# Merged first-layer aggregate buffer with a vector-engine join, thinner tensor-engine waits, and retuned step scheduling constants

A Trainium2 kernel in raw Bass, reviewed for correctness before it was run.

## The reference

~~~python
import numpy as np
import jax
import jax.numpy as jnp
def _softmax(x, axis=-1):
    return jax.nn.softmax(x, axis=axis)
def _gelu(x):
    return jax.nn.gelu(x, approximate=True)
def _silu(x):
    return jax.nn.silu(x)
def _sigmoid(x):
    return jax.nn.sigmoid(x)
def _layernorm(x, axis=-1, eps=1e-05):
    m = jnp.mean(x, axis=axis, keepdims=True)
    v = jnp.var(x, axis=axis, keepdims=True)
    return (x - m) / jnp.sqrt(v + eps)
def _scatter_add(tgt, idx, src, axis=0):
    return tgt.at[idx].add(src)
def _segment_sum(src, seg, n):
    return jax.ops.segment_sum(src, seg, n)
kernel_name = 'mk_adj_resnorm_d2_adj_r2_2effc1'
def setup_inputs(seed: int=0):
    np.random.seed(seed)
    _w = jnp.asarray
    def _rec_inputs():
        import jax
        import jax.numpy as jnp
        _gk = jax.random.key(seed)
        x = -0.000929 + 1 * jax.random.normal(jax.random.fold_in(_gk, 1), (8192, 64), jnp.float32)
        _w = (1.0 + jnp.arange(8192, dtype=jnp.float32)) ** (-0.5)
        _w = _w / _w.mean()
        _pij = jnp.clip(0.00195312 * _w[:, None] * _w[None, :], 0.0, 1.0)
        _a = jax.random.uniform(jax.random.fold_in(_gk, 2), (8192, 8192)) < _pij
        _a = jnp.logical_or(_a, jnp.eye(8192, dtype=bool))
        _af = _a.astype(jnp.float32)
        _af = _af * jax.random.uniform(jax.random.fold_in(_gk, 3), (8192, 8192), jnp.float32, 0.05, 1)
        adj = _af
        return (x, adj)
    x, adj = _rec_inputs()
    def _L0_gnn_setup():
        import jax, jax.numpy as jnp
        import numpy as np
        P_DROP = 0.1
        key = jax.random.key(seed)
        k1, k2, k3 = jax.random.split(key, 3)
        N, D = (8192, 64)
        x = jax.random.normal(k1, (N, D), dtype=jnp.float32)
        adj = jax.random.uniform(k2, (N, N), dtype=jnp.float32)
        u = jax.random.uniform(k3, (N, D), dtype=jnp.float32)
        return {'x': x, 'adj': adj, 'u': u}
    _L0_gnn_all = _L0_gnn_setup()
    _L0_gnn_in = {k: v for k, v in _L0_gnn_all.items() if k in ('u',)}
    del _L0_gnn_all
    def _L1_gnn_setup():
        import jax, jax.numpy as jnp
        import numpy as np
        N, D_IN, D_OUT = (8192, 64, 64)
        AVG_DEG = 32.0
        L2_EPS = 1e-12
        key = jax.random.key(seed)
        kx, ka, kw, kb = jax.random.split(key, 4)
        X = jax.random.normal(kx, (N, D_IN), dtype=jnp.float32)
        adj = (jax.random.uniform(ka, (N, N)) < AVG_DEG / N).astype(jnp.float32)
        bound = 1.0 / np.sqrt(2 * D_IN)
        W = jax.random.uniform(kw, (2 * D_IN, D_OUT), dtype=jnp.float32, minval=-bound, maxval=bound)
        b = jax.random.uniform(kb, (D_OUT,), dtype=jnp.float32, minval=-bound, maxval=bound)
        return {'X': X, 'adj': adj, 'W': W, 'b': b}
    _L1_gnn_all = _L1_gnn_setup()
    _L1_gnn_in = {k: v for k, v in _L1_gnn_all.items() if k in ('W', 'b')}
    del _L1_gnn_all
    return {'x': x, 'adj': adj, 'L0_gnn_u': _L0_gnn_in['u'], 'L1_gnn_W': _L1_gnn_in['W'], 'L1_gnn_b': _L1_gnn_in['b']}
def reference(x, adj, L0_gnn_u, L1_gnn_W, L1_gnn_b):
    import jax
    import jax.numpy as jnp
    def _L0_gnn_ref(x, adj, u):
        import jax, jax.numpy as jnp
        import numpy as np
        P_DROP = 0.1
        keep = (u >= P_DROP).astype(x.dtype)
        x_drop = x * keep / (1.0 - P_DROP)
        return jnp.matmul(adj, x_drop)
    def _L1_gnn_ref(X, adj, W, b):
        import jax, jax.numpy as jnp
        import numpy as np
        N, D_IN, D_OUT = (8192, 64, 64)
        AVG_DEG = 32.0
        L2_EPS = 1e-12
        deg = jnp.clip(jnp.sum(adj, axis=1, keepdims=True) + 1.0, 1.0, None)
        h_neigh = (adj @ X + X) / deg
        concat = jnp.concatenate([X, h_neigh], axis=1)
        z = concat @ W + b
        out = jax.nn.relu(z)
        norm = jnp.linalg.norm(out, axis=1, keepdims=True)
        return out / jnp.maximum(norm, L2_EPS)
    x = _layernorm(x + _L0_gnn_ref(x, adj, L0_gnn_u), axis=-1)
    x = _layernorm(x + _L1_gnn_ref(x, adj, L1_gnn_W, L1_gnn_b), axis=-1)
    return x
_drawn_inputs = setup_inputs
def setup_inputs(seed=0):
    import zlib
    import numpy as np
    out = dict(_drawn_inputs(seed))
    spreads = {}
    factors = {'L1_gnn_b': 3.594}
    for name, (base, spread) in spreads.items():
        noise = np.random.default_rng([zlib.crc32(name.encode()), seed]).standard_normal(out[name].shape)
        drawn = base * np.exp(spread * noise) if base else spread * noise
        out[name] = jnp.asarray(drawn.astype(out[name].dtype))
    for name, factor in factors.items():
        out[name] = (out[name] * factor).astype(out[name].dtype)
    return out
~~~

## The kernel before

This version passed the check below.

~~~python
from collections import namedtuple
from contextlib import ExitStack
import concourse.bass as bass
from concourse import mybir
N, D, P = 8192, 64, 128
BLK = 512
TPB = BLK // P
NB = N // BLK
P_DROP = 0.1
LN_EPS = 1e-5
L2_EPS = 1e-12
SLOTS = 18
KEPT = 12
DEFER = 12
AHEAD = 5
EARLY = 2
CHUNKS = 4
STAGE = 4
Use = namedtuple("Use", "i j slot loads")
def keep_in_sbuf():
    def stay(i, j):
        return range(i, j + 1 if j < DEFER else NB)
    kept, live = set(), [0] * NB
    for i, j in sorted(((i, j) for i in range(NB) for j in range(i, NB)), key=lambda b: (len(stay(*b)), b)):
        if all(live[s] < KEPT for s in stay(i, j)):
            kept.add((i, j))
            for s in stay(i, j):
                live[s] += 1
    return kept
def spread(*lists):
    at = [((n + 0.5) / len(ls), m, x) for m, ls in enumerate(lists) for n, x in enumerate(ls)]
    return [x for _, _, x in sorted(at, key=lambda e: e[:2])]
def step_events(k):
    if k == 0:
        return [("U", j) for j in range(NB)]
    kept = keep_in_sbuf()
    wide = [("U", j) for j in range(k, NB) if (k, j) not in kept]
    band = [("U", j) for j in range(k, NB) if (k, j) in kept]
    low = [("L", j) for j in range(k - 1)]
    pairs = [("C", m, k - 1) for m in range((k + 1) // 2)][::-1] if k - 1 < DEFER else []
    if pairs and k % 2:
        pairs[0] = ("CU",) + pairs[0][1:] + ((band or wide).pop()[1],)
    free = spread(wide, low)
    head, rest = free[:AHEAD], free[AHEAD:]
    hot = [p for p in pairs if all(b in kept or b[0] == k for b in blocks_of(k, p))]
    cold = [p for p in pairs if p not in hot]
    return head + hot[:1] + spread(rest, cold, hot[1:]) + spread(band, [("L", k - 1)])
def closing_order():
    return [NB // 2 - 2, NB // 2 - 1] + list(range(NB // 2 - 3, -1, -1))
def blocks_of(k, ev):
    if ev[0] in "UL":
        return [(k, ev[1])]
    rows = [i for i in (2 * ev[1], 2 * ev[1] + 1) if i <= ev[2]]
    return [(i, ev[2]) for i in rows] + ([(k, ev[3])] if ev[0] == "CU" else [])
def closing_groups(m):
    return [[(i, j) for i in (2 * m, 2 * m + 1) if i <= j] for j in range(max(DEFER, 2 * m), NB)]
def plan():
    kept = keep_in_sbuf()
    groups = [blocks_of(k, ev) for k in range(NB) for ev in step_events(k)]
    groups += [g for m in closing_order() for g in closing_groups(m)]
    order = [b for g in groups for b in g]
    last = {b: n for n, b in enumerate(order)}
    free_at, sums_at, loads_in = [0] * SLOTS, [0] * SLOTS, [0] * SLOTS
    held, uses, loads, sums, met = {}, [], [], 0, set()
    for group in groups:
        begin = len(uses)
        for b in group:
            if b not in held:
                slot = min((s for s in range(SLOTS) if free_at[s] is not None and free_at[s] <= begin),
                           key=lambda s: (free_at[s], s))
                loads.append((b[0], b[1], slot, free_at[slot], sums_at[slot]))
                loads_in[slot] += 1
                free_at[slot] = None
                sums_at[slot] = 0
                held[b] = slot
            slot = held[b]
            if b not in met:
                met.add(b)
                sums += 1
                sums_at[slot] = sums
            uses.append(Use(b[0], b[1], slot, loads_in[slot]))
        for n, b in enumerate(group):
            if begin + n == last[b] or b not in kept:
                free_at[held.pop(b)] = begin + n + 1
    return uses, loads
def graph_layers_kernel(nc: bass.Bass, x: bass.AP, adj: bass.AP, u: bass.AP, w: bass.AP, b: bass.AP, out: bass.AP):
    fp32 = mybir.dt.float32
    ALU = mybir.AluOpType
    ACT = mybir.ActivationFunctionType
    AX = mybir.AxisListType
    PAIRS = NB // 2
    PT = 2 * TPB
    CT = N // P // CHUNKS
    uses, loads = plan()
    events = [step_events(k) for k in range(NB)]
    order = closing_order()
    step_end, group_end, n = [], [], 0
    for k in range(NB):
        for ev in events[k]:
            n += len(blocks_of(k, ev))
            if ev[0] in ("C", "CU"):
                group_end.append(n)
            if ev[0] != "C":
                end = n
        step_end.append(end)
    for m in order:
        n += sum(len(g) for g in closing_groups(m))
        group_end.append(n)
    with ExitStack() as ctx:
        def sb(name, shape):
            return ctx.enter_context(nc.sbuf_tensor(name, shape, fp32))
        def sem(name):
            return ctx.enter_context(nc.semaphore(name))
        adj_slots = sb("adj_slots", [P, SLOTS, TPB, BLK])
        feats = sb("feats", [P, N // P, 2 * D])
        agg2 = sb("agg2", [P, PAIRS, BLK])
        sums = sb("sums", [P, 2 * BLK])
        sums_folded = sb("sums_folded", [P, BLK])
        agg_up = sb("agg_up", [P, BLK])
        agg_low = sb("agg_low", [D, BLK])
        work = sb("work", [P, TPB, D])
        squares = sb("squares", [P, TPB, D])
        stat = sb("stat", [P, 8, PT])
        rdeg = sb("rdeg", [P, N // P])
        ident = sb("ident", [P, P])
        ident_two = sb("ident_two", [P, D])
        ones = sb("ones", [P, 1])
        w_par = sb("w_par", [P, 2, 2 * D])
        bias = sb("bias", [P, D])
        psum = ctx.enter_context(nc.psum_tensor("psum", [P, 8, BLK], fp32))
        UP = [psum[:, 0, :], psum[:, 2, :]]
        LOW = [psum[:, 1, :], psum[:, 3, :]]
        COL = [psum[:, 4, :], psum[:, 5, :]]
        NAT = psum[:, 6, :]
        X1T = psum[:, 7, :]
        operands = sums[:, :].rearrange("p (r n) -> p r n", r=2)
        rows_work, rows_squares, *results = [feats[:, n * PT:(n + 1) * PT, 0:D] for n in range(4)]
        x_stage = adj_slots[:, SLOTS - STAGE:SLOTS - STAGE // 2].rearrange("p s t n -> p (s t n)")
        u_stage = adj_slots[:, SLOTS - STAGE // 2:].rearrange("p s t n -> p (s t n)")
        slot_loaded = [sem(f"slot_loaded{s}") for s in range(SLOTS)]
        xu_loaded = [sem(f"xu_loaded{c}") for c in range(CHUNKS)]
        const_loaded = sem("const_loaded")
        masked = sem("masked")
        xd_ready = sem("xd_ready")
        consts_made = sem("consts_made")
        block_used = sem("block_used")
        summed = sem("summed")
        folded = sem("folded")
        up_out = sem("up_out")
        low_out = sem("low_out")
        nat_done = sem("nat_done")
        nat_read = sem("nat_read")
        ln_var = sem("ln_var")
        ln_std = sem("ln_std")
        x1_ready = sem("x1_ready")
        col_out = sem("col_out")
        x1t_done = sem("x1t_done")
        x1t_out = sem("x1t_out")
        z_done = sem("z_done")
        z_read = sem("z_read")
        agg_ready = sem("agg_ready")
        sq_ready = sem("sq_ready")
        norm_ready = sem("norm_ready")
        result_ready = sem("result_ready")
        stored = [sem(f"stored{q}") for q in range(2)]
        made = sem("made")
        dve_did = sem("dve_did")
        block = ctx.enter_context(nc.Block())
        @block.sync
        def _(sp):
            def load_xu(c):
                part = slice(c * CT * D, (c + 1) * CT * D)
                sp.dma_start(x_stage[:, part], x[:, part]).then_inc(xu_loaded[c], 16)
                sp.dma_start(u_stage[:, part], u[:, part]).then_inc(xu_loaded[c], 16)
            load_xu(0)
            staged = True
            for n, (i, j, slot, used, added) in enumerate(loads):
                if staged and slot >= SLOTS - STAGE:
                    sp.wait_ge(xd_ready, 2 * CHUNKS)
                    staged = False
                if used:
                    sp.wait_ge(block_used, used)
                if added:
                    sp.wait_ge(summed, added)
                sp.dma_start(adj_slots[:, slot], adj[i, j]).then_inc(slot_loaded[slot], 16)
                if n in (2, 4, 6):
                    load_xu(n // 2)
                if n == 8:
                    for par in range(2):
                        own, agg = (1 - par) * D, par * D
                        sp.wait_ge(consts_made, 1)
                        sp.dma_start(w_par[agg:agg + D, par, 0:D], w[D:2 * D, :]).then_inc(const_loaded, 16)
                        sp.dma_start(w_par[own:own + D, par, 0:D], w[D:2 * D, :]).then_inc(const_loaded, 16)
                        sp.dma_start(w_par[own:own + D, par, D:2 * D], w[0:D, :]).then_inc(const_loaded, 16)
                    sp.dma_start(bias[:, :], b.partition_broadcast(P)).then_inc(const_loaded, 16)
        @block.gpsimd
        def _(pool):
            nc.gpsimd.memset(ident[:, :], 0.0).then_inc(made, 1)
            nc.gpsimd.memset(w_par[:, :, :], 0.0).then_inc(made, 1)
            nc.gpsimd.memset(ones[:, :], 1.0).then_inc(made, 1)
            nc.gpsimd.memset(agg2[0:D, 0, :], 0.0).then_inc(made, 1)
            pool.wait_ge(made, 4)
            nc.gpsimd.affine_select(out=ident[:, :], in_=ident[:, :], compare_op=ALU.not_equal, fill=1.0,
                                    base=0, pattern=[[-1, P]], channel_multiplier=1).then_inc(made, 1)
            pool.wait_ge(made, 5)
            nc.gpsimd.tensor_tensor(ident_two[:, :], ident[:, 0:D], ident[:, D:2 * D],
                                    ALU.add).then_inc(consts_made, 1)
        @block.scalar
        def _(act):
            for c in range(CHUNKS):
                tiles = slice(c * CT, (c + 1) * CT)
                part = slice(c * CT * D, (c + 1) * CT * D)
                act.wait_ge(masked, c + 1)
                nc.scalar.activation(feats[:, tiles, 0:D], u_stage[:, part].rearrange("p (t d) -> p t d", d=D),
                                     ACT.Copy, scale=1.0 / (1.0 - P_DROP)).then_inc(xd_ready, 1)
                nc.scalar.copy(feats[:, tiles, D:2 * D],
                               x_stage[:, part].rearrange("p (t d) -> p t d", d=D)).then_inc(xd_ready, 1)
            for k in range(NB):
                act.wait_ge(block_used, step_end[k])
                if k >= 1:
                    act.wait_ge(nat_done, k)
                nc.scalar.copy(agg_up[:, :], UP[k % 2]).then_inc(up_out, 1)
                if k >= 1:
                    nc.scalar.copy(agg_low[:, :], LOW[k % 2][0:D, :]).then_inc(low_out, 1)
                    half = (k % 2) * D
                    nc.scalar.copy(agg2[half:half + D, k // 2, :], LOW[k % 2][D:2 * D, :]).then_inc(low_out, 1)
                act.wait_ge(ln_var, k + 1)
                nc.scalar.activation(stat[:, 3, 0:TPB], stat[:, 2, 0:TPB], ACT.Sqrt).then_inc(ln_std, 1)
            def finish(q):
                act.wait_ge(sq_ready, 2 * q + 1)
                nc.scalar.activation(stat[:, 1, :], stat[:, 0, :], ACT.Sqrt).then_inc(norm_ready, 1)
                act.wait_ge(sq_ready, 2 * q + 2)
                nc.scalar.activation(stat[:, 5, :], stat[:, 4, :], ACT.Sqrt).then_inc(norm_ready, 1)
                act.wait_ge(result_ready, q + 1)
                act.dma_start(out[:, order[q] * PT * D:(order[q] + 1) * PT * D].rearrange("p (t d) -> p t d", d=D),
                              results[q % 2]).then_inc(stored[q % 2], 16)
            for q, m in enumerate(order):
                act.wait_ge(x1t_done, q + 1)
                act.wait_ge(folded, NB)
                if q >= 1:
                    act.wait_ge(z_done, q)
                nc.scalar.copy(operands[D:2 * D, 0, :], X1T[D:2 * D, :]).then_inc(x1t_out, 1)
                nc.scalar.copy(operands[0:D, 1, :], X1T[0:D, :]).then_inc(x1t_out, 1)
                if q >= 1:
                    finish(q - 1)
            finish(PAIRS - 1)
            for q in range(2):
                act.wait_ge(stored[q], 16 * (PAIRS // 2))
        @block.vector
        def _(dve):
            did = [0]
            def then(ins):
                did[0] += 1
                ins.then_inc(dve_did, 1)
                dve.wait_ge(dve_did, did[0])
            def wide(a, t):
                return a.unsqueeze(2).to_broadcast([P, t, D])
            for c in range(CHUNKS):
                part = slice(c * CT * D, (c + 1) * CT * D)
                dve.wait_ge(xu_loaded[c], 32)
                nc.vector.scalar_tensor_tensor(out=u_stage[:, part], in0=u_stage[:, part], scalar=P_DROP,
                                               in1=x_stage[:, part], op0=ALU.is_ge,
                                               op1=ALU.mult).then_inc(masked, 1)
            use = iter(uses)
            added = [0]
            grouped = [0]
            def add_rows(v, first):
                dve.wait_ge(slot_loaded[v.slot], 16 * v.loads)
                left, right = (adj_slots[:, v.slot, t:t + 2].rearrange("p t n -> p (t n)") for t in (0, 2))
                if added[0]:
                    dve.wait_ge(summed, added[0])
                if first and added[0]:
                    dve.wait_ge(folded, v.i)
                added[0] += 1
                if first:
                    nc.vector.tensor_tensor(sums[:, :], left, right, ALU.add).then_inc(summed, 1)
                else:
                    then(nc.vector.tensor_tensor(sums[:, :], sums[:, :], left, ALU.add))
                    nc.vector.tensor_tensor(sums[:, :], sums[:, :], right, ALU.add).then_inc(summed, 1)
            def fold_rows(k):
                dve.wait_ge(summed, added[0])
                if k >= 1:
                    dve.wait_ge(nat_done, k)
                nc.vector.tensor_tensor(sums_folded[:, :], sums[:, 0:BLK], sums[:, BLK:2 * BLK],
                                        ALU.add).then_inc(folded, 1)
            def centre_and_square(h, sq, total, t):
                then(nc.vector.tensor_reduce(total, h, AX.X, ALU.add))
                then(nc.vector.scalar_tensor_tensor(out=h, in0=wide(total, t), scalar=-1.0 / D, in1=h,
                                                    op0=ALU.mult, op1=ALU.add))
                then(nc.vector.tensor_tensor(sq, h, h, ALU.mult))
                then(nc.vector.tensor_reduce(total, sq, AX.X, ALU.add))
            def norm_rows(k):
                tiles = slice(k * TPB, (k + 1) * TPB)
                h = work[:, :, :]
                agg = NAT[:, 0:TPB * D].rearrange("p (t d) -> p t d", d=D)
                dve.wait_ge(nat_done, k + 1)
                dve.wait_ge(xd_ready, 2 * CHUNKS)
                if k >= 1:
                    dve.wait_ge(x1_ready, k)
                then(nc.vector.tensor_tensor(h, agg, feats[:, tiles, D:2 * D], ALU.add))
                then(nc.vector.tensor_scalar(rdeg[:, tiles], NAT[:, TPB * D:TPB * D + TPB], 1.0, 1.0,
                                             ALU.add, ALU.max))
                nc.vector.reciprocal(rdeg[:, tiles], rdeg[:, tiles]).then_inc(nat_read, 1)
                centre_and_square(h, squares[:, :, :], stat[:, 0, 0:TPB], TPB)
                nc.vector.tensor_scalar(stat[:, 2, 0:TPB], stat[:, 0, 0:TPB], 1.0 / D, LN_EPS, ALU.mult,
                                        ALU.add).then_inc(ln_var, 1)
                dve.wait_ge(ln_std, k + 1)
                then(nc.vector.reciprocal(stat[:, 5, 0:TPB], stat[:, 3, 0:TPB]))
                nc.vector.tensor_tensor(feats[:, tiles, D:2 * D], h, wide(stat[:, 5, 0:TPB], TPB),
                                        ALU.mult).then_inc(x1_ready, 1)
            def add_column(m, j):
                g = grouped[0]
                top = 2 * D if 2 * m + 1 <= j else D
                row = min(j, 2 * m + 1)
                dve.wait_ge(block_used, group_end[g])
                if row >= 1:
                    dve.wait_ge(low_out, 2 * row)
                else:
                    dve.wait_ge(consts_made, 1)
                if g:
                    dve.wait_ge(col_out, g)
                nc.vector.tensor_tensor(agg2[0:top, m, :], COL[g % 2][0:top, :], agg2[0:top, m, :],
                                        ALU.add).then_inc(col_out, 1)
                grouped[0] += 1
            for k in range(NB):
                first = True
                for e, ev in enumerate(events[k]):
                    if e == EARLY and k >= 1:
                        norm_rows(k - 1)
                    if ev[0] in ("C", "CU"):
                        vs = [next(use) for _ in range(len(blocks_of(k, ev)))]
                        add_column(ev[1], ev[2])
                        if ev[0] == "CU":
                            add_rows(vs[-1], first)
                            first = False
                    else:
                        add_rows(next(use), first)
                        first = False
                fold_rows(k)
            norm_rows(NB - 1)
            def finish(q):
                m = order[q]
                tiles = slice(m * PT, (m + 1) * PT)
                z = psum[:, 2 * (q % 2):2 * (q % 2) + 2, :].rearrange("p r (c w) -> p (r c) w", w=2 * D)
                own = feats[:, tiles, D:2 * D]
                y = results[q % 2]
                dve.wait_ge(z_done, q + 1)
                if q >= 1:
                    dve.wait_ge(result_ready, q)
                if q >= 2:
                    dve.wait_ge(stored[q % 2], 16 * (q // 2))
                then(nc.vector.tensor_tensor(rows_work, z[:, :, 0:D], wide(rdeg[:, tiles], PT), ALU.mult))
                nc.vector.tensor_tensor(rows_work, z[:, :, D:2 * D], rows_work, ALU.add).then_inc(z_read, 1)
                dve.wait_ge(z_read, q + 1)
                then(nc.vector.tensor_tensor(rows_work, rows_work,
                                             bias[:, :].unsqueeze(1).to_broadcast([P, PT, D]), ALU.add))
                then(nc.vector.scalar_tensor_tensor(out=rows_squares, in0=rows_work, scalar=0.0,
                                                    in1=rows_work, op0=ALU.max, op1=ALU.mult))
                then(nc.vector.tensor_reduce(stat[:, 0, :], rows_squares, AX.X, ALU.add))
                nc.vector.tensor_scalar(stat[:, 0, :], stat[:, 0, :], L2_EPS * L2_EPS, None,
                                        ALU.max).then_inc(sq_ready, 1)
                dve.wait_ge(norm_ready, 2 * q + 1)
                then(nc.vector.reciprocal(stat[:, 2, :], stat[:, 1, :]))
                then(nc.vector.scalar_tensor_tensor(out=rows_work, in0=rows_work, scalar=0.0,
                                                    in1=wide(stat[:, 2, :], PT), op0=ALU.max, op1=ALU.mult))
                then(nc.vector.tensor_tensor(rows_work, rows_work, own, ALU.add))
                centre_and_square(rows_work, rows_squares, stat[:, 3, :], PT)
                nc.vector.tensor_scalar(stat[:, 4, :], stat[:, 3, :], 1.0 / D, LN_EPS, ALU.mult,
                                        ALU.add).then_inc(sq_ready, 1)
                dve.wait_ge(norm_ready, 2 * q + 2)
                then(nc.vector.reciprocal(stat[:, 6, :], stat[:, 5, :]))
                nc.vector.tensor_tensor(y, rows_work, wide(stat[:, 6, :], PT),
                                        ALU.mult).then_inc(result_ready, 1)
            grouped_in_steps = grouped[0]
            dve.wait_ge(x1_ready, NB)
            dve.wait_ge(block_used, step_end[-1])
            dve.wait_ge(const_loaded, 7 * 16)
            for q, m in enumerate(order):
                g = grouped[0]
                dve.wait_ge(block_used, group_end[g])
                dve.wait_ge(col_out, grouped_in_steps)
                dve.wait_ge(low_out, 2 * (NB - 1))
                if q >= 1:
                    dve.wait_ge(z_done, q)
                nc.vector.tensor_tensor(operands[0:D, 0, :], COL[g % 2][0:D, :], agg2[0:D, m, :],
                                        ALU.add).then_inc(agg_ready, 1)
                nc.vector.tensor_tensor(operands[D:2 * D, 1, :], COL[g % 2][D:2 * D, :], agg2[D:2 * D, m, :],
                                        ALU.add).then_inc(agg_ready, 1)
                grouped[0] += 1
                if q >= 1:
                    finish(q - 1)
            finish(PAIRS - 1)
        @block.tensor
        def _(pe):
            use = iter(uses)
            grouped = [0]
            def arrived(v):
                pe.wait_ge(slot_loaded[v.slot], 16 * v.loads)
                return adj_slots[:, v.slot]
            def up(k, v, halves, seen, todo):
                blk = arrived(v)
                if v.i == 0 and v.j % (NB // CHUNKS) == 0:
                    pe.wait_ge(xd_ready, 2 * (v.j // (NB // CHUNKS)) + 2)
                for t, h in enumerate(halves):
                    todo[h] -= 1
                    yield nc.tensor.matmul(UP[k % 2][h * D:(h + 1) * D, :], feats[:, v.j * TPB + t, 0:D],
                                           blk[:, t, :], start=not seen[h], stop=not todo[h])
                    seen[h] = True
            def column(bank, v, seen, last):
                blk = arrived(v)
                h = v.i % 2
                for t in range(TPB):
                    yield nc.tensor.matmul(bank[h * D:(h + 1) * D, :], feats[:, v.j * TPB + t, D:2 * D],
                                           blk[:, t, :], start=not seen[h], stop=last and t == TPB - 1)
                    seen[h] = True
            def turn_back(k):
                pe.wait_ge(up_out, k + 1)
                if k >= 1:
                    pe.wait_ge(low_out, 2 * k)
                    pe.wait_ge(nat_read, k)
                else:
                    pe.wait_ge(consts_made, 1)
                for c in range(TPB):
                    cols = slice(c * P, (c + 1) * P)
                    nc.tensor.matmul(NAT[:, c * D:(c + 1) * D], agg_up[:, cols], ident_two[:, :],
                                     start=True, stop=k == 0)
                    if k >= 1:
                        nc.tensor.matmul(NAT[:, c * D:(c + 1) * D], agg_low[:, cols], ident[0:D, 0:D],
                                         start=False, stop=True)
                pe.wait_ge(folded, k + 1)
                for c in range(TPB):
                    done = nc.tensor.matmul(NAT[:, TPB * D + c:TPB * D + c + 1], sums_folded[:, c * P:(c + 1) * P],
                                            ones[:, :], start=True, stop=True)
                done.then_inc(nat_done, 1)
            for k in range(NB):
                if k >= 2:
                    pe.wait_ge(up_out, k - 1)
                    if k >= 3:
                        pe.wait_ge(low_out, 2 * (k - 2))
                seen = [False, False]
                todo = [0, 0]
                for ev in events[k]:
                    for h in ((0, 1, 0, 1) if ev[0] == "U" else (1, 1, 1, 1) if ev[0] == "CU" else ()):
                        todo[h] += 1
                assert min(todo) > 0
                lows, lows_todo = 0, TPB * k
                for e, ev in enumerate(events[k]):
                    if e == EARLY and k >= 1:
                        turn_back(k - 1)
                    if ev[0] == "U":
                        for done in up(k, next(use), (0, 1, 0, 1), seen, todo):
                            pass
                        done.then_inc(block_used, 1)
                    elif ev[0] == "L":
                        v = next(use)
                        blk = arrived(v)
                        pe.wait_ge(x1_ready, v.j + 1)
                        for t in range(TPB):
                            done = nc.tensor.matmul(LOW[k % 2], feats[:, v.j * TPB + t, :], blk[:, t, :],
                                                    start=not lows, stop=lows == lows_todo - 1)
                            lows += 1
                        done.then_inc(block_used, 1)
                    else:
                        g = grouped[0]
                        vs = [next(use) for _ in range(len(blocks_of(k, ev)))]
                        pe.wait_ge(x1_ready, ev[2] + 1)
                        if g >= 2:
                            pe.wait_ge(col_out, g - 1)
                        fresh = [False, False]
                        one = column(COL[g % 2], vs[0], fresh, True)
                        two = (up(k, vs[1], (1, 1, 1, 1), seen, todo) if ev[0] == "CU"
                               else column(COL[g % 2], vs[1], fresh, True))
                        for done_one, done in zip(one, two):
                            pass
                        done_one.then_inc(block_used, 1)
                        done.then_inc(block_used, 1)
                        grouped[0] += 1
            def turn_x1(q):
                m = order[q]
                pe.wait_ge(x1_ready, 2 * m + 2)
                if q >= 1:
                    pe.wait_ge(x1t_out, 2 * q)
                for c in range(TPB):
                    for par in range(2):
                        half = (1 - par) * D
                        done = nc.tensor.matmul(X1T[half:half + D, c * P:(c + 1) * P],
                                                feats[:, (2 * m + par) * TPB + c, D:2 * D], ident[:, :],
                                                start=True, stop=True)
                done.then_inc(x1t_done, 1)
            def times_w(q):
                pe.wait_ge(agg_ready, 2 * q + 2)
                pe.wait_ge(x1t_out, 2 * q + 2)
                if q >= 2:
                    pe.wait_ge(z_read, q - 1)
                for par in range(2):
                    for c in range(TPB):
                        done = nc.tensor.matmul(psum[:, 2 * (q % 2) + par, c * P:(c + 1) * P],
                                                operands[:, par, c * P:(c + 1) * P],
                                                w_par[:, par, :], start=True, stop=True)
                done.then_inc(z_done, 1)
            pe.wait_ge(const_loaded, 7 * 16)
            in_steps = grouped[0]
            for q, m in enumerate(order):
                turn_x1(q)
                g = grouped[0]
                if q >= 2:
                    pe.wait_ge(agg_ready, 2 * (q - 1))
                else:
                    pe.wait_ge(col_out, in_steps - 1 + q)
                fresh = [False, False]
                ended = 0
                for pair in closing_groups(m):
                    j = pair[0][1]
                    vs = [next(use) for _ in pair]
                    pe.wait_ge(x1_ready, j + 1)
                    runs = [column(COL[g % 2], v, fresh, j == NB - 1) for v in vs]
                    for dones in zip(*runs):
                        pass
                    for done in dones:
                        done.then_inc(block_used, 1)
                    if ended < 2 <= ended + len(pair):
                        if q == 0:
                            turn_back(NB - 1)
                        else:
                            times_w(q - 1)
                    ended += len(pair)
                grouped[0] += 1
            times_w(PAIRS - 1)
def kernel(x, adj, L0_gnn_u, L1_gnn_W, L1_gnn_b):
    import numpy as np
    import concourse.bacc as bacc
    from concourse.bass_utils import run_bass_kernel_spmd
    def by_tiles(a):
        return np.ascontiguousarray(np.asarray(a).reshape(N // P, P, D).transpose(1, 0, 2)).reshape(P, -1)
    nc = bacc.Bacc("TRN2", target_bir_lowering=False, num_devices=1)
    arrays = {
        "x": by_tiles(x),
        "adj": np.ascontiguousarray(
            np.asarray(adj).reshape(NB, BLK, NB, TPB, P).transpose(0, 2, 4, 3, 1)),
        "u": by_tiles(L0_gnn_u),
        "w": np.ascontiguousarray(L1_gnn_W),
        "b": np.ascontiguousarray(L1_gnn_b),
    }
    args = [nc.dram_tensor(f"in_{name}", a.shape, mybir.dt.float32, kind="ExternalInput").ap()
            for name, a in arrays.items()]
    out = nc.dram_tensor("out", (P, N // P * D), mybir.dt.float32, kind="ExternalOutput").ap()
    graph_layers_kernel(nc, *args, out)
    r = run_bass_kernel_spmd(nc, [{f"in_{name}": a for name, a in arrays.items()}], core_ids=[0])
    got = r.results[0]["out"]
    return np.ascontiguousarray(got.reshape(P, N // P, D).transpose(1, 0, 2)).reshape(N, D)
~~~

## The change

The change shortens the turn-back path between steps. The scalar engine copies only the upper part into one buffer `agg1`, the vector engine adds the lower part to it straight from PSUM, and the tensor engine needs one identity matmul per 128 columns instead of two. Waits on the tensor queue that earlier waits already imply are dropped, and `x1_known` skips repeated waits on `x1_ready`. The event order is retuned with longer runs, more work ahead of the first column group, a later turn-back, and one more column handled inside the steps.

~~~diff
--- before.py
+++ after.py
@@ -10,11 +10,11 @@
 LN_EPS = 1e-5
 L2_EPS = 1e-12
 SLOTS = 18
 KEPT = 12
-DEFER = 12
-AHEAD = 5
-EARLY = 2
+DEFER = 13
+AHEAD = 8
+EARLY = 3
 CHUNKS = 4
 STAGE = 4
 Use = namedtuple("Use", "i j slot loads")
 def keep_in_sbuf():
@@ -26,10 +26,11 @@
             kept.add((i, j))
             for s in stay(i, j):
                 live[s] += 1
     return kept
+RUN = 2
 def spread(*lists):
-    at = [((n + 0.5) / len(ls), m, x) for m, ls in enumerate(lists) for n, x in enumerate(ls)]
+    at = [((n - n % RUN + 0.5) / len(ls), m, x) for m, ls in enumerate(lists) for n, x in enumerate(ls)]
     return [x for _, _, x in sorted(at, key=lambda e: e[:2])]
 def step_events(k):
     if k == 0:
         return [("U", j) for j in range(NB)]
@@ -115,10 +116,9 @@
         feats = sb("feats", [P, N // P, 2 * D])
         agg2 = sb("agg2", [P, PAIRS, BLK])
         sums = sb("sums", [P, 2 * BLK])
         sums_folded = sb("sums_folded", [P, BLK])
-        agg_up = sb("agg_up", [P, BLK])
-        agg_low = sb("agg_low", [D, BLK])
+        agg1 = sb("agg1", [P, BLK])
         work = sb("work", [P, TPB, D])
         squares = sb("squares", [P, TPB, D])
         stat = sb("stat", [P, 8, PT])
         rdeg = sb("rdeg", [P, N // P])
@@ -147,8 +147,9 @@
         summed = sem("summed")
         folded = sem("folded")
         up_out = sem("up_out")
         low_out = sem("low_out")
+        joined = sem("joined")
         nat_done = sem("nat_done")
         nat_read = sem("nat_read")
         ln_var = sem("ln_var")
         ln_std = sem("ln_std")
@@ -218,11 +219,10 @@
             for k in range(NB):
                 act.wait_ge(block_used, step_end[k])
                 if k >= 1:
                     act.wait_ge(nat_done, k)
-                nc.scalar.copy(agg_up[:, :], UP[k % 2]).then_inc(up_out, 1)
+                nc.scalar.copy(agg1[:, :], UP[k % 2]).then_inc(up_out, 1)
                 if k >= 1:
-                    nc.scalar.copy(agg_low[:, :], LOW[k % 2][0:D, :]).then_inc(low_out, 1)
                     half = (k % 2) * D
                     nc.scalar.copy(agg2[half:half + D, k // 2, :], LOW[k % 2][D:2 * D, :]).then_inc(low_out, 1)
                 act.wait_ge(ln_var, k + 1)
                 nc.scalar.activation(stat[:, 3, 0:TPB], stat[:, 2, 0:TPB], ACT.Sqrt).then_inc(ln_std, 1)
@@ -282,8 +282,12 @@
                 if k >= 1:
                     dve.wait_ge(nat_done, k)
                 nc.vector.tensor_tensor(sums_folded[:, :], sums[:, 0:BLK], sums[:, BLK:2 * BLK],
                                         ALU.add).then_inc(folded, 1)
+            def join_low(k):
+                dve.wait_ge(up_out, k + 1)
+                nc.vector.tensor_tensor(agg1[0:D, :], LOW[k % 2][0:D, :], agg1[0:D, :],
+                                        ALU.add).then_inc(joined, 1)
             def centre_and_square(h, sq, total, t):
                 then(nc.vector.tensor_reduce(total, h, AX.X, ALU.add))
                 then(nc.vector.scalar_tensor_tensor(out=h, in0=wide(total, t), scalar=-1.0 / D, in1=h,
                                                     op0=ALU.mult, op1=ALU.add))
@@ -313,9 +317,9 @@
                 top = 2 * D if 2 * m + 1 <= j else D
                 row = min(j, 2 * m + 1)
                 dve.wait_ge(block_used, group_end[g])
                 if row >= 1:
-                    dve.wait_ge(low_out, 2 * row)
+                    dve.wait_ge(low_out, row)
                 else:
                     dve.wait_ge(consts_made, 1)
                 if g:
                     dve.wait_ge(col_out, g)
@@ -324,8 +328,10 @@
                 grouped[0] += 1
             for k in range(NB):
                 first = True
                 for e, ev in enumerate(events[k]):
+                    if e == 1 and k >= 2:
+                        join_low(k - 1)
                     if e == EARLY and k >= 1:
                         norm_rows(k - 1)
                     if ev[0] in ("C", "CU"):
                         vs = [next(use) for _ in range(len(blocks_of(k, ev)))]
@@ -336,8 +342,9 @@
                     else:
                         add_rows(next(use), first)
                         first = False
                 fold_rows(k)
+            join_low(NB - 1)
             norm_rows(NB - 1)
             def finish(q):
                 m = order[q]
                 tiles = slice(m * PT, (m + 1) * PT)
@@ -378,9 +385,9 @@
             for q, m in enumerate(order):
                 g = grouped[0]
                 dve.wait_ge(block_used, group_end[g])
                 dve.wait_ge(col_out, grouped_in_steps)
-                dve.wait_ge(low_out, 2 * (NB - 1))
+                dve.wait_ge(low_out, NB - 1)
                 if q >= 1:
                     dve.wait_ge(z_done, q)
                 nc.vector.tensor_tensor(operands[0:D, 0, :], COL[g % 2][0:D, :], agg2[0:D, m, :],
                                         ALU.add).then_inc(agg_ready, 1)
@@ -393,8 +400,13 @@
         @block.tensor
         def _(pe):
             use = iter(uses)
             grouped = [0]
+            known = [0]
+            def x1_known(j):
+                if j >= known[0]:
+                    known[0] = j + 1
+                    pe.wait_ge(x1_ready, j + 1)
             def arrived(v):
                 pe.wait_ge(slot_loaded[v.slot], 16 * v.loads)
                 return adj_slots[:, v.slot]
             def up(k, v, halves, seen, todo):
@@ -415,29 +427,24 @@
                     seen[h] = True
             def turn_back(k):
                 pe.wait_ge(up_out, k + 1)
                 if k >= 1:
-                    pe.wait_ge(low_out, 2 * k)
+                    pe.wait_ge(joined, k)
                     pe.wait_ge(nat_read, k)
                 else:
                     pe.wait_ge(consts_made, 1)
                 for c in range(TPB):
                     cols = slice(c * P, (c + 1) * P)
-                    nc.tensor.matmul(NAT[:, c * D:(c + 1) * D], agg_up[:, cols], ident_two[:, :],
-                                     start=True, stop=k == 0)
-                    if k >= 1:
-                        nc.tensor.matmul(NAT[:, c * D:(c + 1) * D], agg_low[:, cols], ident[0:D, 0:D],
-                                         start=False, stop=True)
+                    nc.tensor.matmul(NAT[:, c * D:(c + 1) * D], agg1[:, cols], ident_two[:, :],
+                                     start=True, stop=True)
                 pe.wait_ge(folded, k + 1)
                 for c in range(TPB):
                     done = nc.tensor.matmul(NAT[:, TPB * D + c:TPB * D + c + 1], sums_folded[:, c * P:(c + 1) * P],
                                             ones[:, :], start=True, stop=True)
                 done.then_inc(nat_done, 1)
             for k in range(NB):
-                if k >= 2:
-                    pe.wait_ge(up_out, k - 1)
-                    if k >= 3:
-                        pe.wait_ge(low_out, 2 * (k - 2))
+                if k >= 3:
+                    pe.wait_ge(low_out, k - 2)
                 seen = [False, False]
                 todo = [0, 0]
                 for ev in events[k]:
                     for h in ((0, 1, 0, 1) if ev[0] == "U" else (1, 1, 1, 1) if ev[0] == "CU" else ()):
@@ -453,18 +460,18 @@
                         done.then_inc(block_used, 1)
                     elif ev[0] == "L":
                         v = next(use)
                         blk = arrived(v)
-                        pe.wait_ge(x1_ready, v.j + 1)
+                        x1_known(v.j)
                         for t in range(TPB):
                             done = nc.tensor.matmul(LOW[k % 2], feats[:, v.j * TPB + t, :], blk[:, t, :],
                                                     start=not lows, stop=lows == lows_todo - 1)
                             lows += 1
                         done.then_inc(block_used, 1)
                     else:
                         g = grouped[0]
                         vs = [next(use) for _ in range(len(blocks_of(k, ev)))]
-                        pe.wait_ge(x1_ready, ev[2] + 1)
+                        x1_known(ev[2])
                         if g >= 2:
                             pe.wait_ge(col_out, g - 1)
                         fresh = [False, False]
                         one = column(COL[g % 2], vs[0], fresh, True)
@@ -476,9 +483,9 @@
                         done.then_inc(block_used, 1)
                         grouped[0] += 1
             def turn_x1(q):
                 m = order[q]
-                pe.wait_ge(x1_ready, 2 * m + 2)
+                x1_known(2 * m + 1)
                 if q >= 1:
                     pe.wait_ge(x1t_out, 2 * q)
                 for c in range(TPB):
                     for par in range(2):
@@ -511,9 +518,9 @@
                 ended = 0
                 for pair in closing_groups(m):
                     j = pair[0][1]
                     vs = [next(use) for _ in pair]
-                    pe.wait_ge(x1_ready, j + 1)
+                    x1_known(j)
                     runs = [column(COL[g % 2], v, fresh, j == NB - 1) for v in vs]
                     for dones in zip(*runs):
                         pass
                     for done in dones:
~~~

## The check

The check is the build for the chip, then a run in the instruction-level simulator with its race detector on. The run must end, and the outputs must be finite and agree with the reference within bounds. The ways it can end:

A. it passes
B. a data race: two accesses to the same memory (SBUF, PSUM or DRAM) that nothing orders, a PSUM bank conflict among them
C. a semaphore race: a wait that different increments can meet, or an increment or clear that is not ordered with a wait and can change what the wait sees
D. deadlock or hang: instructions wait on each other for ever, whether the build finds the cycle, the simulator stops, or the run times out
E. NaN or inf turns up in an output or on the way
F. wrong values: finite, but they differ from the reference by more than the check allows
G. a read of memory that was never written or still holds another tile's data, or an access out of bounds
H. the build refuses the kernel: no space, an operand or instruction that the hardware rules do not allow, or a check of the builder such as low-precision accumulation
I. the chip stops the program with an error

## The review, before the run

**LOW banks (1 and 3), the most changed.** PE writes them. ACT reads partitions 64–127 and DVE now reads 0–63 in `join_low`.
- RAW: ACT waits `block_used, step_end[k]`, which covers the last L event, and then raises `up_out`. DVE waits `up_out, k + 1`, so the order is transitive.
- WAR: step k reuses the bank of step k-2. The ACT half is covered by `pe.wait_ge(low_out, k - 2)`, with one increment per step from k=1. The DVE half is covered by `turn_back(k-2)`, run by PE in step k-1 with `pe.wait_ge(joined, k)`, here k-2. Step 2 is the first use of LOW[0].

**UP banks.** The removed wait `up_out, k - 1` is implied by `turn_back(k-2)` in step k-1, which waits for that same value. At k=2, `turn_back(0)` waits for 1.

**`agg1`.** ACT writes after `nat_done >= k`, DVE adds after `up_out >= k+1`, and PE reads after `joined >= k`. ACT's next write waits for the following `nat_done`. Calls of `join_low` run over 1..15, so `joined` ends at 15, which `turn_back(15)` needs. Row block 0 has no low part and skips it.

**`low_out` rescaled.** There is one increment per step. `add_column` waits `row`, the closing waits 15, and no factor of 2 remains. PE itself waits only up to 13. `times_w(0)`, which overwrites bank 1, waits for `agg_ready`, which DVE raises after `low_out >= 15`.

**Deadlock.** A column event in step k needs x1(k-1), so it must follow `turn_back(k-1)` at e=3.
- With DEFER=13 the kept set is offsets 0–3 below column 13, plus (0,4), (1,5), (5,9), (6,10), plus (11..15, 13..15) on or above the diagonal.
- `free` then has 10, 11, 11, 11, 10, 10, 11, 11, 11, 12, 10, 11, 12, 13, 14 entries for k=1..15. The head is always 8 long, and the first C or CU sits at index 8.
- L events in the head need at most x1(k-2), made in step k-1.
- `join_low(k-1)` at e=1 depends only on PE finishing step k-1. `turn_back(k-1)` then needs only DVE events already issued.
- In the closing, m=6 starts with the pair at j=13, so `turn_back(15)` comes before j=15 needs x1(15).

**Slots.** At most 12 blocks are held, plus one for CU and two for a cold pair, so 15 of 18. Step 0 fills slots 0–15 in order, so the stage area is first touched at load 14, after all `load_xu` calls. Loads still wait for the previous occupant's uses and row sums.

**Column 12 moved into steps.** Step 13 adds it. Its CU is (12,12) with (13,15), `top` is D, and `row` is 12. That makes 49 groups in the steps, and PE and DVE use the same parity. Closing columns 13–15 complete every row.

**`spread` with RUN.** Ties keep list order, so every event appears once. Each step still ends with U or L events, so `step_end` holds.

**`x1_known`.** It is monotonic on one in-order queue, so a skipped wait was already met.

**Numerics and space.** `ident_two` adds both halves of `agg1`, giving the same sum as before. SBUF comes to about 204.5 KiB, less than before. `join_low` has one PSUM and one SBUF input, as `add_column` does.

**Least trust.** After `up_out`, ACT's `LOW[k % 2][D:2 * D, :]` copy and DVE's `LOW[k % 2][0:D, :]` read run at the same moment in one bank with nothing ordering them. The earlier version had no such overlap. The Trainium skill's PSUM page puts collisions at bank × 32-partition quadrant. These are quadrants 2–3 against 0–1, both are reads, and the destinations are disjoint, so it is legal. Only a detector that works on whole banks would object.

A 80%, B 11%, C 1%, D 4%, E 0.5%, F 1.5%, G 1%, H 0.5%, I 0.5%

Forecast: A.

## The result

The version passed the check.

## An earlier try

An earlier version of this change failed with a data race:

~~~text
RaceCondition: Single-core race (core 0)
WRITE(feats) without proper synchronization with prior op READ(feats) which is PE instruction #105, but this WRITE is only synchronized with PE instructions through #84.
Prior Instruction I-3513 :  PE Matmult wait:S[slot_loaded0]>=16 out=[dt.float32@psum_set+2048:[[4096, 64], [1, 512]]] in=[dt.float32@adj_slots_set:[[36864, 128], [1, 512]], dt.float32@feats_set+64:[[8192, 128], [1, 64]]] start_tensor_calc=True stop_tensor_calc=False tile_size=(128, 64) tile_position=(0, 0) 
Current Instruction I-1299 : DVE TensorTensor wait:S[dve_did]>=24 out=[dt.float32@feats_set+64:[[8192, 128], [128, 4], [1, 64]]] in=[dt.float32@work_set:[[256, 128], [1, 256]], dt.float32@stat_set+40:[[64, 128], [1, 4], [0, 64]]] op=AluOpType.mult  update:S[x1_ready]++1
~~~

From that version to this one:

~~~diff
--- before.py
+++ after.py
@@ -405,7 +405,7 @@
             def x1_known(j):
                 if j >= known[0]:
                     known[0] = j + 1
-                    x1_known(j)
+                    pe.wait_ge(x1_ready, j + 1)
             def arrived(v):
                 pe.wait_ge(slot_loaded[v.slot], 16 * v.loads)
                 return adj_slots[:, v.slot]
@@ -519,7 +519,7 @@
                 for pair in closing_groups(m):
                     j = pair[0][1]
                     vs = [next(use) for _ in pair]
-                    pe.wait_ge(x1_ready, j + 1)
+                    x1_known(j)
                     runs = [column(COL[g % 2], v, fresh, j == NB - 1) for v in vs]
                     for dones in zip(*runs):
                         pass
~~~

## Why

**`x1_known`.** This is the one place where a run decides. In the earlier try the helper set `known[0] = j + 1` and then called `x1_known(j)`. The inner call found `j >= known[0]` false and returned, so no wait on `x1_ready` was ever issued through the helper. Only the direct wait in the closing groups remained.

The report can be placed by counting.
- Step 0 issues 16 `U` events of four matmuls, 64 in all. Step 1 issues three `U` events before `EARLY`, which makes 76. `turn_back(0)` adds eight, which makes 84, the last one the report knows to be ordered.
- The head of step 1 holds five more `U` events, up to 104. #105 is then the first matmul of the `CU` event at index 8. Its output at `psum_set+2048` is bank 4, `COL[0]`, and its input `feats_set+64` is x1 of tile 0.
- On the vector engine, `dve_did>=24` is 15 from step 0, two from step 1's first three events and seven from `norm_rows(0)`. The writer is therefore that call's last instruction, which raises `x1_ready`.

The tensor engine could read x1 of row block 0 while it was being written. The present helper issues `pe.wait_ge(x1_ready, j + 1)`. Skipping a repeat is sound because the tensor queue has already passed a wait for an equal or larger value.

**LOW banks.** Step k rewrites the bank of step k-2.
- The scalar engine's half is released by `pe.wait_ge(low_out, k - 2)`.
- The vector engine's half has no wait at the top of the step. It is covered by `pe.wait_ge(joined, k)` inside `turn_back(k-2)`, which the same queue passes in step k-1. For k=3 that is `joined >= 1`, passed in step 2. Dropping the `joined` wait would leave the read of `agg1` without order (not run). The reuse of the bank would still follow the wait for x1 of block k-2 in step k-1, since `norm_rows(k-2)` comes after `join_low(k-2)` on the vector queue.

**UP banks.** The removed wait `up_out, k - 1` is the value that `turn_back(k-2)` already waits for in step k-1.

**`agg1`.** The chain is the scalar copy, `up_out`, `join_low`, `joined`, the identity matmuls, `nat_done`, and the next copy behind `act.wait_ge(nat_done, k)`. There are 14 joins inside the steps and one after them, which makes the 15 that `turn_back(15)` needs.

**`low_out`.** One increment per step for k=1..15 gives 15, and the closing wait is `NB - 1`. An old wait of `2 * (NB - 1)` left in place would ask for 30 and never be met (not run).

**Schedule.** A column event in step k needs x1 of block k-1, made after `turn_back(k-1)` at e=3. The head of eight puts the first such event at index 8. `join_low(k-1)` at e=1 comes before the turn-back that needs it. In the closing, the pair at j=13 stands before `turn_back(15)`, which is possible because x1 of block 13 was made in step 14; j=14 and j=15 come after it.

**Numbers.** `ident_two` still adds both halves of the buffer. Each `NAT` column range is now written by a single matmul with start and stop set, so nothing accumulates in that bank.

**Not settled.** No run leaves out the `joined` or `low_out` waits. The earlier try stopped in step 1, before any `join_low`, so it says nothing about that function. The pass shows that the detector accepts the scalar and vector reads of one LOW bank. It does not show whether they overlapped in simulated time.

## On a chip

The scalar copy of `LOW[k % 2][D:2 * D, :]` and the vector read of `LOW[k % 2][0:D, :]` have no order between them and may meet in one bank on a chip. The PSUM page of the Trainium skill reports that such pairs collide per bank and 32-partition quadrant and ran clean in different quadrants, which is the case here. That rests on the page and the code; no chip run of this kernel is shown.

## The review in hindsight

The forecast was right. Two steps decided it. The review tied the removed `up_out` wait and the vector engine's half of the LOW reuse to waits the tensor queue had already passed, in `turn_back(k-2)`, and it split the LOW bank by quadrant, 0–1 against 2–3, before judging the unordered reads. The pass agrees with both.

The weight was placed unevenly. The join got the "least trust" paragraph, while `x1_known` got one line: "It is monotonic on one in-order queue, so a skipped wait was already met." That argues for the skipped waits and does not say that the first wait is really issued. The earlier try failed at exactly that point. The conclusion holds for this version, where `pe.wait_ge(x1_ready, j + 1)` stands inside the branch, but that line deserved to be quoted.

## What to carry to other kernels

When waits are moved into a helper that skips repeats, first check that the helper issues the wait at all on its first call, and only then that skipping is sound. The earlier try here failed because the bookkeeping was updated and the wait was never emitted. When a wait is removed as redundant, name the earlier wait on the same engine that covers it, with its value worked out for the first step that reuses the buffer. When two engines read one PSUM bank with no order between them, compare their 32-partition quadrants, as the Trainium skill's PSUM page states the collision rule.
